# A change to a kernel

A Trainium2 kernel in Tile for eight cores. Each change is traced through the code before it is run; then its result is given, and at the end why.

## The inputs

From the reference program:

~~~python
kernel_name = 'mk_recurrent_d1_jaxref_r8_84aeb4'
~~~

The reference program's inputs, by name, type and shape, before any split over the cores:

~~~text
L0_attn_hidden_states: bfloat16 [4, 512, 512]
L0_attn_W_in: bfloat16 [2048, 512]
L0_attn_conv_w: bfloat16 [1024, 4]
L0_attn_conv_b: bfloat16 [1024]
L0_attn_Wx: bfloat16 [64, 1024]
L0_attn_dt_ln_w: bfloat16 [32]
L0_attn_b_ln_w: bfloat16 [16]
L0_attn_c_ln_w: bfloat16 [16]
L0_attn_Wdt: bfloat16 [1024, 32]
L0_attn_dt_bias: bfloat16 [1024]
L0_attn_A: bfloat16 [1024, 16]
L0_attn_D_param: bfloat16 [1024]
L0_attn_W_out: bfloat16 [512, 1024]
L0_ffn_w_gate: bfloat16 [1376, 512]
L0_ffn_w_up: bfloat16 [1376, 512]
L0_ffn_w_down: bfloat16 [512, 1376]
~~~

## The kernel

This version passes the check below.

~~~python
from concourse import mybir
import concourse.bass as bass
from concourse.libnrt import CoreAddress, get_dma_mask_from_physical
from concourse.replica_groups import logical_to_physical_core_id
AF = mybir.ActivationFunctionType
ALU = mybir.AluOpType
AX = mybir.AxisListType
BF = mybir.dt.bfloat16
F32 = mybir.dt.float32
POOL = mybir.EngineType.Pool
ACT = mybir.EngineType.Activation
G8 = [list(range(8))]
T = 512
H = 512
N = 16
R = 32
DJ = 4
IT = 6
CHUNKS = [(0, 128), (128, 256), (384, 128)]
UGS = [(0, 128), (128, 256), (384, 128)]
EXP_SET = "natural_log_exp_and_others"
SILU_SET = "silu_and_others"
def input_shard_spec():
    return {
        "L0_attn_hidden_states": (("core_a", "core_b"), None, None),
        "L0_attn_conv_w": ("hbm", None),
        "L0_attn_conv_b": ("hbm",),
        "L0_attn_Wx": (None, "hbm"),
        "L0_attn_Wdt": ("hbm", None),
        "L0_attn_dt_bias": ("hbm",),
        "L0_attn_A": ("hbm", None),
        "L0_attn_D_param": ("hbm",),
        "L0_attn_W_out": (None, "hbm"),
        "L0_ffn_w_gate": ("hbm", None),
        "L0_ffn_w_up": ("hbm", None),
        "L0_ffn_w_down": (None, "hbm"),
    }
def _route(arm, r):
    core = arm.logical - arm.logical % 8 + r
    phys = logical_to_physical_core_id(core, arm.node_id_4)
    dst = CoreAddress.from_physical(phys)
    mask = get_dma_mask_from_physical(arm.pa.phys, phys)
    return dict(pid=dst.pnc, routing_id=dst.rid, dma_engine_mask=mask)
def _incs(arm, src, dst):
    base = arm.logical - arm.logical % 8
    a = logical_to_physical_core_id(base + src, arm.node_id_4)
    b = logical_to_physical_core_id(base + dst, arm.node_id_4)
    return bin(get_dma_mask_from_physical(a, b)).count("1")
def kernel(tc, ins, outs):
    nc = tc.nc
    out = outs[0]
    g = {k.replace("L0_attn_", "").replace("L0_ffn_", ""): v for k, v in ins.items()}
    x_d = g["hidden_states"]
    NC_ = len(CHUNKS)
    with (
        tc.sbuf_pool(name="const", bufs=1) as cp,
        tc.sbuf_pool(name="work", bufs=2) as wp,
        tc.sbuf_pool(name="alias", bufs=1) as ap_,
        tc.sbuf_pool(name="hq", bufs=3) as hq,
        tc.psum_pool(name="psb", bufs=2) as psb,
        tc.psum_pool(name="psm", bufs=2) as psm,
        tc.psum_pool(name="psf", bufs=1) as psf,
        tc.psum_pool(name="psy", bufs=1) as psy,
        tc.tile_pool(name="dram", bufs=1, space=bass.MemoryType.DRAM) as dp,
        tc.manual_schedule(engines={ACT}),
    ):
        def C(shape, dt, name):
            return cp.tile(shape, dt, name=name)
        x_sb = ap_.tile([128, 4, H], BF, name="x_sb", tag="a1")
        xv = x_d[0, :, :].rearrange("(b p) h -> p b h", p=128)
        nc.scalar.dma_start(out=x_sb[:, 0, :], in_=xv[:, 0, :])
        nc.scalar.dma_start(out=x_sb[:, 1, :], in_=xv[:, 1, :])
        nc.scalar.preload_act_table_set(EXP_SET)
        nc.scalar.dma_start(out=x_sb[:, 2:4, :], in_=xv[:, 2:4, :])
        def vec4(name, w):
            t = C([128, 4, w], BF, name + "_sb")
            nc.sync.dma_start(out=t[:], in_=g[name][:, :].rearrange("(j p) n -> p j n", p=128))
            return t
        pid = nc.sync.partition_id()
        p = nc.sync.snap(pid % 2)
        wuT = ap_.tile([128, 4, 512], BF, name="wuT", tag="a2")
        wgT = C([128, 4, 512], BF, "wgT")
        wxT = C([128, 4, 64], BF, "wxT")
        woT = C([128, 4, 512], BF, "woT")
        fgT = C([128, 4, 688], BF, "fgT")
        fuT = C([128, 4, 688], BF, "fuT")
        fdT = C([128, IT, 512], BF, "fdT")
        Win = g["W_in"]
        convw_b = vec4("conv_w", 4)
        nc.sync.dma_start_transpose(out=wuT[:], in_=Win[bass.ds(p * 512, 512), :])
        nc.sync.dma_start_transpose(out=wxT[:], in_=g["Wx"][:, :])
        rows = C([1, 512], BF, "rows")
        nc.sync.dma_start(out=rows[:], in_=g["conv_b"][:].rearrange("(o n) -> o n", o=1))
        wdt_b = vec4("Wdt", R)
        wdtT = C([33, 4, 128], BF, "wdtT")
        nc.sync.dma_start(out=wdtT[32:33, :, :], in_=g["dt_bias"][:].rearrange("(o j n) -> o j n", o=1, j=4))
        lnw = C([128, 64], BF, "lnw")
        for nm, o, w in (("dt_ln_w", 0, 32), ("b_ln_w", 32, 16), ("c_ln_w", 48, 16)):
            nc.sync.dma_start(
                out=lnw[:, o:o + w],
                in_=g[nm][:].rearrange("(o n) -> o n", o=1).to_broadcast([128, w]))
        A_b = vec4("A", N)
        D_b = C([128, 4], BF, "D_b")
        nc.sync.dma_start(out=D_b[:], in_=g["D_param"][:].rearrange("(j p) -> p j", p=128))
        xo = C([128, 4, 256], BF, "xo")
        ident = C([128, 128], BF, "ident")
        nc.gpsimd.memset(ident[:], 0.0)
        nc.gpsimd.affine_select(
            out=ident[:], in_=ident[:], compare_op=ALU.not_equal, fill=1.0, base=0,
            pattern=[[-1, 128]], channel_multiplier=1)
        eps5 = C([128, 1], F32, "eps5")
        nc.gpsimd.memset(eps5[:], 1e-5)
        mhalf = C([128, 8], F32, "mhalf")
        nc.gpsimd.memset(mhalf[:], -0.5)
        rinv = C([128, 3], F32, "rinv")
        nc.gpsimd.memset(rinv[:], 1.0 / 16)
        nc.gpsimd.memset(rinv[:, 0:1], 1.0 / 32)
        ones = C([1, 512], BF, "ones")
        nc.gpsimd.memset(ones[:], 1.0)
        uraw = C([128, 4, 3 + T], BF, "uraw")
        nc.gpsimd.memset(uraw[:, :, 0:3], 0.0)
        NA = 6
        LA = 4
        idx16 = C([128, 128, N], BF, "idx16")
        nc.gpsimd.tensor_copy(idx16[:], ident[:].rearrange("p (t o) -> p t o", o=1).to_broadcast([128, 128, N]))
        a_bufs = []
        for i in range(NA):
            t = C([128, 1024], F32, f"abuf{i}")
            tl = CHUNKS[0][1]
            nc.gpsimd.memset(t[:].rearrange("p (n t) -> p n t", t=tl)[:, :, 0:1], 0.0)
            a_bufs.append(t)
        zcol = C([128, 8], F32, "zcol")
        nc.gpsimd.memset(zcol[:], 0.0)
        gath = C([128, 8, 4, 256], BF, "gath")
        last_memset = nc.gpsimd.memset(gath[:].rearrange("p a b c -> p (a b c)").bitcast(F32), 0.0)
        cw_f = C([128, 4, 4], F32, "cw_f")
        nc.vector.tensor_copy(cw_f[:], convw_b[:])
        dconv = ap_.tile([128, 4, 4, 128], BF, name="dconv", tag="a3")
        dD = C([128, 4, 128], BF, "dD")
        A_f = C([128, 4, N], F32, "A_f")
        D_f = C([128, 4], F32, "D_f")
        xnT = C([128, 4, T], BF, "xnT")
        st = C([128, 4, 6], F32, "st")
        mv = C([128, 4, 2], F32, "mv")
        rs = C([128, 4], F32, "rs")
        xn = x_sb
        u = C([128, 4, T], BF, "u")
        gs = C([128, 4, T], BF, "gs")
        fga = C([128, IT, T], BF, "fga")
        delta = C([128, 4, T], F32, "delta")
        diagB = C([128, 4, 128, N], BF, "diagB")
        duT = C([128, 4, 512], BF, "duT")
        Cbc = C([128, N, T], BF, "Cbc")
        ssm_s = C([128, 4, 64], F32, "ssm_s")
        ssm_r = C([128, 4, 64], F32, "ssm_r")
        s_r = C([128, 4, 256], BF, "s_r")
        f_r = C([128, 4, 256], BF, "f_r")
        gsil = C([128, 4, 256], BF, "gsil")
        act = fga
        p0 = C([128, 4, N], BF, "p0")
        a0 = C([128, 4, N], F32, "a0")
        ct_d = dp.tile([N, T], BF, name="ct_d")
        def ln_stage(bl):
            for b in bl:
                nc.vector.bn_stats(st[:, b, :], x_sb[:, b, :])
                nc.vector.bn_aggr(mv[:, b, :], st[:, b, :])
            b0, b1 = bl[0], bl[-1] + 1
            nc.scalar.activation(rs[:, b0:b1], mv[:, b0:b1, 1], AF.Ln, bias=eps5[:])
            nc.scalar.activation(rs[:, b0:b1], rs[:, b0:b1], AF.Exp, scale=-0.5)
            for b in bl:
                nc.vector.tensor_scalar(
                    xn[:, b, :], x_sb[:, b, :], mv[:, b, 0:1], rs[:, b:b + 1],
                    ALU.subtract, ALU.mult)
                pt = psm.tile([128, 4, 128], BF, name="pt", tag="mm")
                for k in range(4):
                    nc.tensor.transpose(pt[:, k, :], xn[:, b, k * 128:(k + 1) * 128], ident[:])
                nc.vector.tensor_copy(xnT[:, :, b * 128:(b + 1) * 128], pt[:])
        def u_stage(t0, tl):
            w = 4 if tl == 128 else 2
            def tile_():
                return psb.tile([128, w, 1024 // w], F32, name="pu", tag="pb")
            for j0 in range(0, 4, w):
                pu = tile_()
                for jj in range(w):
                    j = j0 + jj
                    for k in range(4):
                        nc.tensor.matmul(pu[:, jj, 0:tl], wuT[:, k, j * 128:(j + 1) * 128],
                                         xnT[:, k, t0:t0 + tl], start=k == 0, stop=k == 3)
                nc.vector.tensor_copy(uraw[:, j0:j0 + w, 3 + t0:3 + t0 + tl], pu[:, :, 0:tl])
            for j0 in range(0, 4, w):
                pc = tile_()
                for jj in range(w):
                    j = j0 + jj
                    for k in range(4):
                        nc.tensor.matmul(pc[:, jj, 0:tl], dconv[:, j, k, :],
                                         uraw[:, j, t0 + k:t0 + k + tl], start=k == 0, stop=False)
                    nc.tensor.matmul(pc[:, jj, 0:tl], rows[0:1, j * 128:(j + 1) * 128],
                                     ones[:, 0:tl], start=False, stop=True)
                nc.scalar.activation(u[:, j0:j0 + w, t0:t0 + tl], pc[:, :, 0:tl], AF.Silu)
        fst = {}
        lazy = {}
        def fsb():
            if "f" not in lazy:
                lazy["f"] = ap_.tile([128, 2, 4, 256], BF, name="f_sb", tag="a2")
            return lazy["f"]
        def ssb():
            if "s" not in lazy:
                lazy["s"] = ap_.tile([128, 2, 4, 256], BF, name="s_sb", tag="a3")
            return lazy["s"]
        def u2_mm(t0):
            pu = psf.tile([128, 4, 128], F32, name="pu2", tag="ff")
            for j in range(4):
                for k in range(4):
                    nc.tensor.matmul(pu[:, j, :], wuT[:, k, j * 128:(j + 1) * 128],
                                     xnT[:, k, t0:t0 + 128], start=k == 0, stop=k == 3)
            fst[0] = pu
        def u2_ev(t0):
            nc.scalar.copy(uraw[:, :, 3 + t0:3 + t0 + 128], fst[0][:])
        def conv2_mm(t0):
            pc = psf.tile([128, 4, 128], F32, name="pc2", tag="ff")
            for j in range(4):
                for k in range(4):
                    nc.tensor.matmul(pc[:, j, :], dconv[:, j, k, :],
                                     uraw[:, j, t0 + k:t0 + k + 128], start=k == 0, stop=False)
                nc.tensor.matmul(pc[:, j, :], rows[0:1, j * 128:(j + 1) * 128],
                                 ones[:, 0:128], start=False, stop=True)
            fst[0] = pc
        def conv2_ev(t0):
            nc.scalar.copy(u[:, :, t0:t0 + 128], fst[0][:])
        def ssm_mm(t0, tl):
            nb = tl // 128
            pss = psm.tile([128, 4, 64], F32, name="pss", tag="mm")
            for bb in range(nb):
                for j in range(4):
                    nc.tensor.matmul(pss[:, bb, :], u[:, j, t0 + bb * 128:t0 + (bb + 1) * 128],
                                     wxT[:, j, :], start=j == 0, stop=j == 3)
            b0 = t0 // 128
            nc.vector.tensor_copy(ssm_s[:, b0:b0 + nb, :], pss[:, 0:nb, :])
        def gate_mm(j):
            pg = psf.tile([128, T], F32, name="pg", tag="ff")
            for k in range(4):
                nc.tensor.matmul(pg[:], wgT[:, k, j * 128:(j + 1) * 128], xnT[:, k, :], start=k == 0, stop=k == 3)
            fst[0] = pg
        def gate_ev(j):
            nc.scalar.copy(gs[:, j, :], fst[0][:])
        nst = {}
        def norm_a(c):
            t0, tl = CHUNKS[c]
            b0, nb = t0 // 128, tl // 128
            sm = wp.tile([128, nb, 64], F32, name="sm", tag=f"sm{nb}")
            nc.vector.tensor_add(sm[:], ssm_s[:, b0:b0 + nb, :], ssm_r[:, b0:b0 + nb, :])
            sq = wp.tile([128, nb, 64], F32, name="sq", tag=f"sq{nb}")
            nc.vector.tensor_mul(sq[:], sm[:], sm[:])
            ss = wp.tile([128, nb, 3], F32, name="ss", tag=f"ss{nb}")
            nc.vector.reduce_sum(ss[:, :, 0:1], sq[:, :, 0:32], axis=AX.X)
            nc.vector.reduce_sum(ss[:, :, 1:3], sq[:, :, 32:64].rearrange("p b (g n) -> p b g n", g=2), axis=AX.X)
            nc.vector.tensor_mul(ss[:], ss[:], rinv[:].rearrange("p (o g) -> p o g", o=1).to_broadcast([128, nb, 3]))
            nc.vector.tensor_scalar(ss[:], ss[:], 1e-6, None, ALU.add)
            rr = wp.tile([128, nb, 3], F32, name="rr", tag=f"rr{nb}")
            nc.gpsimd.tensor_tensor(rr[:].rearrange("p b g -> p (b g)"), ss[:].rearrange("p b g -> p (b g)"),
                                    mhalf[:, 0:3 * nb], ALU.pow)
            sw = wp.tile([128, nb, 64], F32, name="sw", tag=f"sw{nb}")
            nc.vector.tensor_mul(sw[:], sm[:], lnw[:].rearrange("p (o g) -> p o g", o=1).to_broadcast([128, nb, 64]))
            nbt = wp.tile([128, nb, 96], BF, name="nb", tag=f"nb{nb}")
            nc.gpsimd.memset(nbt[:, :, 32:64], 1.0)
            nc.vector.tensor_mul(nbt[:, :, 0:32], sw[:, :, 0:32], rr[:, :, 0:1].to_broadcast([128, nb, 32]))
            nc.vector.tensor_mul(nbt[:, :, 64:96].rearrange("p b (g n) -> p b g n", g=2),
                                 sw[:, :, 32:64].rearrange("p b (g n) -> p b g n", g=2),
                                 rr[:, :, 1:3].rearrange("p b (g o) -> p b g o", o=1).to_broadcast([128, nb, 2, 16]))
            ptn = psm.tile([96, nb, 128], BF, name="ptn", tag="mm")
            for bb in range(nb):
                nc.tensor.transpose(ptn[:, bb, :], nbt[:, bb, :], ident[:])
            smT = wp.tile([96, tl], BF, name="smT", tag=f"smT{nb}")
            nc.vector.tensor_copy(smT[:], ptn[:].rearrange("p b t -> p (b t)"))
            nc.sync.dma_start(out=ct_d[:, t0:t0 + tl], in_=smT[80:96, :])
            for h in range(2):
                nc.sync.dma_start(
                    out=Cbc[:, h * 8:h * 8 + 8, t0:t0 + tl],
                    in_=ct_d[h * 8:h * 8 + 8, t0:t0 + tl].rearrange("(o n) t -> o n t", o=1).to_broadcast([128, 8, tl]))
            nst[c] = (nbt, smT)
        def mk_diag(c, bb):
            t0, tl = CHUNKS[c]
            nbt, _ = nst[c]
            nc.vector.tensor_tensor(
                diagB[:, t0 // 128 + bb, :, :], idx16[:],
                nbt[:, bb, 64:80].rearrange("p (o n) -> p o n", o=1).to_broadcast([128, 128, N]),
                ALU.mult)
        zst = {}
        y2 = ap_.tile([128, 4, T], BF, name="y2", tag="a1")
        def nb_z(c, j0):
            t0, tl = CHUNKS[c]
            w = 2 if c == 0 else 512 // tl
            _, smT = nst[c]
            pz = psm.tile([128, w, tl], F32, name="pz", tag="mm")
            for jj in range(w):
                nc.tensor.matmul(pz[:, jj, :], wdtT[:, j0 + jj, :], smT[0:33, :], start=True, stop=True)
            zt = wp.tile([128, 512], F32, name="zt", tag="zt")[:, 0:w * tl].rearrange("p (w t) -> p w t", w=w)
            nc.vector.tensor_scalar(zt, pz[:], 40.0, None, ALU.min)
            zst[c, j0] = (pz, zt)
        def nb_sp(c, j0):
            pz, zt = zst[c, j0]
            nc.scalar.activation(zt, zt, AF.Exp)
            nc.scalar.activation(zt, zt, AF.Ln, bias=1.0)
        def nb_du(c, j0):
            t0, tl = CHUNKS[c]
            w = 2 if c == 0 else 512 // tl
            js = slice(j0, j0 + w)
            pz, zt = zst[c, j0]
            nc.vector.tensor_tensor(delta[:, js, t0:t0 + tl], zt, pz[:], ALU.max)
            du = wp.tile([128, 512], BF, name="du", tag="du")[:, 0:w * tl].rearrange("p (w t) -> p w t", w=w)
            nc.vector.tensor_mul(du, delta[:, js, t0:t0 + tl], u[:, js, t0:t0 + tl])
            zst[c, j0] = du
        def nb_T(c, j0):
            t0, tl = CHUNKS[c]
            w, nb = (2 if c == 0 else 512 // tl), tl // 128
            du = zst[c, j0]
            ptd = psm.tile([128, nb, w, 128], BF, name="ptd", tag="mm")
            for b2 in range(nb):
                for jj in range(w):
                    nc.tensor.transpose(ptd[:, b2, jj, :], du[:, jj, b2 * 128:(b2 + 1) * 128], ident[:])
            zst[c, j0] = ptd
        def nb_ev(c, j0):
            t0, tl = CHUNKS[c]
            b0, w, nb = t0 // 128, (2 if c == 0 else 512 // tl), tl // 128
            ptd = zst[c, j0]
            nc.scalar.copy(duT[:, b0:b0 + nb, j0 * 128:(j0 + w) * 128],
                           ptd[:].rearrange("p b j t -> p b (j t)"))
        def a0_mul(c):
            t0, tl = CHUNKS[c]
            nc.vector.tensor_tensor(a0[:], A_f[:], delta[:, :, t0:t0 + 1].to_broadcast([128, 4, N]), ALU.mult)
        def a0_exp(c):
            nc.scalar.activation(a0[:], a0[:], AF.Exp)
        lay = [CHUNKS[0][1]] * NA
        pyt = psy.tile([128, 512], F32, name="pyt")
        order = [(c, j, gr) for c, (t0, tl) in enumerate(CHUNKS) for j in range(4) for gr in range(N * tl // 1024)]
        ngrp = len(order)
        first = {c: order.index((c, 0, 0)) for c in range(NC_)}
        first[NC_] = ngrp
        pbs, hs, qs = {}, {}, {}
        def gparams(gi):
            c, j, gr = order[gi]
            t0, tl = CHUNKS[c]
            G = 1024 // tl
            return c, j, gr, t0, tl, G, gr * G
        def g_exps(gi):
            c, j, gr, t0, tl, G, n0 = gparams(gi)
            k = gi % NA
            at = a_bufs[k][:].rearrange("p (n t) -> p n t", t=tl)
            if lay[k] != tl:
                lay[k] = tl
                nc.scalar.activation(at[:, :, 0:1], zcol[:, 0:G].rearrange("p (g o) -> p g o", o=1), AF.Copy)
            for i in range(G):
                nc.scalar.activation(at[:, i, 1:tl], delta[:, j, t0 + 1:t0 + tl], AF.Exp,
                                     scale=A_f[:, j, n0 + i:n0 + i + 1])
        def g_b(gi):
            c, j, gr, t0, tl, G, n0 = gparams(gi)
            b0, nb = t0 // 128, tl // 128
            pb = psb.tile([128, G, tl], F32, name="pb", tag="pb")
            per = 512 // tl
            for np_ in range(2):
                s0 = np_ * per
                for bb in range(nb):
                    nc.tensor.matmul(
                        pb[:, s0:s0 + per, bb * 128:(bb + 1) * 128],
                        duT[:, b0 + bb, j * 128:(j + 1) * 128],
                        diagB[:, b0 + bb, :, n0 + s0:n0 + s0 + per].rearrange("p t n -> p n t"),
                        start=True, stop=True)
                if c > 0:
                    nc.tensor.matmul(pb[:, s0:s0 + per, 0], ident[:],
                                     p0[:, j, n0 + s0:n0 + s0 + per],
                                     start=False, stop=True, skip_group_check=True)
            pbs[gi] = pb
        def g_scan(gi):
            c, j, gr, t0, tl, G, n0 = gparams(gi)
            h = hq.tile([128, G, tl], BF, name="h", tag="h")
            nc.vector.tensor_tensor_scan(
                h[:].rearrange("p n t -> p (n t)"), a_bufs[gi % NA][:],
                pbs.pop(gi)[:].rearrange("p n t -> p (n t)"), 0.0, ALU.mult, ALU.add)
            hs[gi] = h
        def g_carry(gi):
            c, j, gr, t0, tl, G, n0 = gparams(gi)
            if c + 1 < NC_:
                nc.gpsimd.tensor_copy(p0[:, j, n0:n0 + G], hs[gi][:, :, tl - 1])
        def g_q(gi, eng):
            c, j, gr, t0, tl, G, n0 = gparams(gi)
            q = hq.tile([128, G, tl], BF, name="q", tag="q")
            h = hs.pop(gi)
            qs[gi] = q
            return eng.tensor_tensor(q[:], h[:], Cbc[:, n0:n0 + G, t0:t0 + tl], ALU.mult)
        def py_of(gi):
            c, j, gr, t0, tl, G, n0 = gparams(gi)
            return pyt[:, (j % 2) * 256:(j % 2) * 256 + tl]
        def g_sum(gi):
            c, j, gr, t0, tl, G, n0 = gparams(gi)
            py = py_of(gi)
            if gr == 0:
                nc.tensor.matmul(py, dD[:, j, :], u[:, j, t0:t0 + tl], start=True, stop=False)
            q = qs.pop(gi)
            for i in range(G):
                nc.tensor.matmul(py, ident[:], q[:, i, :], start=False, stop=n0 + i == N - 1)
        def g_y(gi):
            c, j, gr, t0, tl, G, n0 = gparams(gi)
            if n0 + G == N:
                ys = y2[:, j, t0:t0 + tl]
                if c == NC_ - 1:
                    nc.vector.tensor_mul(ys, py_of(gi), gs[:, j, t0:t0 + tl])
                else:
                    nc.scalar.copy(ys, py_of(gi))
        def carry(c, j):
            nc.gpsimd.tensor_tensor(p0[:, j, :], p0[:, j, :], a0[:, j, :], ALU.mult)
        def gating(c):
            t0, tl = CHUNKS[c]
            if c != NC_ - 1:
                nc.vector.tensor_mul(y2[:, :, t0:t0 + tl], y2[:, :, t0:t0 + tl], gs[:, :, t0:t0 + tl])
        ost = {}
        def op_mm(b, j0, j1):
            if j0 == 0:
                ost[b] = psm.tile([128, 512], F32, name="po", tag="mm")
            for j in range(j0, j1):
                nc.tensor.matmul(ost[b][:], y2[:, j, b * 128:(b + 1) * 128], woT[:, j, :],
                                 start=j == 0, stop=j == 3)
        def op_ev(b):
            nc.scalar.copy(ssb()[:, :, b, :], ost.pop(b)[:].rearrange("p (f h) -> p f h", f=2))
        def ffn_gate(it):
            i0 = it * 128 if it < 5 else 560
            pg = psf.tile([128, T], F32, name="fg", tag="ff")
            for k in range(4):
                nc.tensor.matmul(pg[:], fgT[:, k, i0:i0 + 128], xnT[:, k, :], start=k == 0, stop=k == 3)
            fst[0] = pg
        def ffn_gate_ev(it):
            nc.scalar.copy(fga[:, it, :], fst[0][:])
        def silus():
            nc.scalar.preload_act_table_set(SILU_SET)
            t0, tl = UGS[-1]
            nc.scalar.activation(u[:, :, t0:T], u[:, :, t0:T], AF.Silu)
            nc.scalar.activation(gs[:], gs[:], AF.Silu)
            for hh in range(2):
                s = slice(hh * 3, hh * 3 + 3)
                nc.scalar.activation(fga[:, s, :], fga[:, s, :], AF.Silu)
            nc.scalar.preload_act_table_set(EXP_SET)
        def ffn_up(it):
            i0 = it * 128 if it < 5 else 560
            pu = psf.tile([128, T], F32, name="fu", tag="ff")
            for k in range(4):
                nc.tensor.matmul(pu[:], fuT[:, k, i0:i0 + 128], xnT[:, k, :], start=k == 0, stop=k == 3)
            fst[0] = pu
        def ffn_up_ev(it):
            nc.vector.tensor_mul(act[:, it, :], fst[0][:], fga[:, it, :])
        def ffn_down(b):
            pd = psf.tile([128, 512], F32, name="pd", tag="ff")
            for it in range(IT):
                nc.tensor.matmul(pd[:], act[:, it, b * 128:(b + 1) * 128], fdT[:, it, :],
                                 start=it == 0, stop=it == IT - 1)
            fst[0] = pd
        def ffn_down_ev(b):
            nc.scalar.copy(fsb()[:, :, b, :], fst[0][:].rearrange("p (f h) -> p f h", f=2))
        def send_peer(cc, dst, src, sem):
            for arm in tc.SwitchCoreId([POOL], n=128):
                me = arm.logical % 8
                cc.remote_dma(dst, src, remote_sem=cc.sems[sem], **_route(arm, me ^ 1))
            cc.wait_inc(cc.sems[sem], 16, acquire=[dst], expected_ns=1500)
        def late_weights():
            nc.sync.dma_start_transpose(out=wgT[:], in_=Win[bass.ds(p * 512 + 1024, 512), :])
            nc.sync.dma_start_transpose(out=fgT[:], in_=g["w_gate"][:, :])
            nc.sync.dma_start_transpose(out=fuT[:], in_=g["w_up"][:, :])
            for half in range(2):
                o0 = p * 256 if half == 0 else 256 - p * 256
                nc.sync.dma_start_transpose(
                    out=fdT[:, 0:5, half * 256:(half + 1) * 256],
                    in_=g["w_down"][bass.ds(o0, 256), 0:640])
                nc.sync.dma_start_transpose(
                    out=fdT[:, 5:6, half * 256:(half + 1) * 256],
                    in_=g["w_down"][bass.ds(o0, 256), 560:688])
                nc.sync.dma_start_transpose(
                    out=woT[:, :, half * 256:(half + 1) * 256],
                    in_=g["W_out"][bass.ds(o0, 256), :])
            nc.gpsimd.memset(fdT[0:80, 5, :], 0.0)
            nc.sync.dma_start(
                out=xo[:], in_=x_d[0, :, bass.ds(p * 256, 256)].rearrange("(b p) h -> p b h", p=128))
        warm = psf.tile([128, 512], F32, name="warm", tag="ff")
        for i in range(52):
            nc.tensor.matmul(warm[:, 0:128], ident[:], ident[:], start=True, stop=True)
        nbu = UGS[0][1] // 128
        ln_stage(list(range(nbu)))
        for j in range(4):
            for k in range(4):
                if j < 3:
                    nc.vector.tensor_scalar(dconv[:, j, k, :], ident[:], cw_f[:, j, k:k + 1], None, ALU.mult)
                else:
                    nc.scalar.mul(dconv[:, j, k, :], ident[:], cw_f[:, j, k:k + 1])
        for b in range(nbu, 4):
            ln_stage([b])
        nc.scalar.preload_act_table_set(SILU_SET)
        def pin(ins, behind):
            tc.add_manual_dep(ins, behind.ins.name, mybir.DependencyInfo(
                mybir.DependencyClass.NoSync, mybir.DependencyReason.DATA), reason="order")
        b1, b2 = nbu, UGS[-1][0] // 128
        with tc.collective(replica_groups=G8, alternate_barrier_sems=True, shared_outs=[ssm_r[:]], sems=2) as cc:
            pin(cc.barrier_signals[0], last_memset)
            u_stage(*UGS[0])
            ssm_mm(*UGS[0])
            send_peer(cc, ssm_r[:, 0:b1, :], ssm_s[:, 0:b1, :], 0)
            ptw = psm.tile([128, 4, 128], BF, name="ptw", tag="mm")
            for j in range(4):
                nc.tensor.transpose(ptw[0:32, j, :], wdt_b[:, j, :], ident[:])
            nc.vector.tensor_copy(wdtT[0:32, :, :], ptw[0:32, :, :])
            norm_a(0)
            u_stage(*UGS[1])
            ssm_mm(*UGS[1])
            send_peer(cc, ssm_r[:, b1:b2, :], ssm_s[:, b1:b2, :], 1)
        late_weights()
        nc.vector.tensor_copy(A_f[:], A_b[:])
        nc.vector.tensor_copy(D_f[:], D_b[:])
        for j in range(4):
            nc.vector.tensor_scalar(dD[:, j, :], ident[:], D_f[:, j:j + 1], None, ALU.mult)
        nc.scalar.preload_act_table_set(EXP_SET)
        for j0 in (0, 2):
            nb_z(0, j0)
        for j0 in (0, 2):
            nb_sp(0, j0)
        for j0 in (0, 2):
            nb_du(0, j0)
            nb_T(0, j0)
            nb_ev(0, j0)
            if j0 == 0:
                mk_diag(0, 0)
        pre, post = {}, {}
        def P(i, f, *a):
            pre.setdefault(i, []).append((f, a))
        def Q(i, f, *a):
            post.setdefault(i, []).append((f, a))
        def run(d, i):
            for f, a in d.pop(i, []):
                f(*a)
        def slot(i, g_end=ngrp):
            run(pre, i)
            if 0 <= i - 2 < ngrp:
                g_sum(i - 2)
            if 0 <= i - 3 < ngrp:
                g_y(i - 3)
            if i + 1 < ngrp:
                g_b(i + 1)
            if i + LA < ngrp:
                g_exps(i + LA)
            if i < ngrp:
                g_scan(i)
            r = None
            if 0 <= i - 1 < ngrp:
                g_carry(i - 1)
                r = g_q(i - 1, nc.gpsimd)
            run(post, i)
            return r
        t2 = UGS[-1][0]
        for a_, i in ((0, 0), (2, 1)):
            Q(i, nb_z, 1, a_)
            P(i + 1, nb_sp, 1, a_)
            Q(i + 1 + (a_ > 0), nb_du, 1, a_)
            Q(i + 2 + (a_ > 0), nb_T, 1, a_)
            P(i + 3 + (a_ > 0), nb_ev, 1, a_)
        Q(3, a0_mul, 1)
        P(5, a0_exp, 1)
        Q(4, mk_diag, 1, 0)
        Q(5, mk_diag, 1, 1)
        Q(2, u2_mm, t2)
        P(3, u2_ev, t2)
        Q(3, conv2_mm, t2)
        P(4, conv2_ev, t2)
        for j in range(4):
            Q(4 + j, gate_mm, j)
            P(5 + j, gate_ev, j)
        for it in range(IT):
            Q(8 + it, ffn_gate, it)
            P(9 + it, ffn_gate_ev, it)
        S2 = 14
        P(S2, silus)
        Q(S2 + 1, ssm_mm, *UGS[-1])
        for it in range(IT):
            Q(S2 + 1 + it, ffn_up, it)
            Q(S2 + 2 + it, ffn_up_ev, it)
        for b in range(4):
            Q(S2 + 8 + b, ffn_down, b)
            P(S2 + 9 + b, ffn_down_ev, b)
        Q(first[1] - 2, carry, 1, 0)
        man = tc.manual_schedule(engines={POOL, mybir.EngineType.PE, mybir.EngineType.DVE})
        with man:
            g_b(0)
            for gi in range(LA):
                g_exps(gi)
            norm_a(1)
            for gi in range(7):
                slot(gi)
            lastq = slot(7)
            with tc.collective(replica_groups=G8, alternate_barrier_sems=True, shared_outs=[s_r[:], f_r[:], gath[:], ssm_r[:, 3:4, :]], sems=2 + 2 * NC_) as cc:
                def f_exchange():
                    send_peer(cc, f_r[:], fsb()[:, 1, :, :], 0)
                def f_sum():
                    nc.vector.tensor_add(gsil[:], fsb()[:, 0, :, :], f_r[:])
                def f_silu():
                    nc.scalar.preload_act_table_set(SILU_SET)
                    nc.scalar.activation(gsil[:], gsil[:], AF.Silu)
                def s_send(c):
                    t0, tl = CHUNKS[c]
                    bs = slice(t0 // 128, (t0 + tl) // 128)
                    send_peer(cc, s_r[:, bs, :], ssb()[:, 1, bs, :], 2 + c)
                def comb(c):
                    t0, tl = CHUNKS[c]
                    bs = slice(t0 // 128, (t0 + tl) // 128)
                    nbk = tl // 128
                    t1 = wp.tile([128, nbk, 256], BF, name="t1", tag=f"t1{nbk}")
                    nc.vector.tensor_add(t1[:], ssb()[:, 0, bs, :], s_r[:, bs, :])
                    nc.vector.tensor_mul(t1[:], t1[:], gsil[:, bs, :])
                    nc.vector.tensor_add(gath[:, 0, bs, :], t1[:], xo[:, bs, :])
                def gsend(c):
                    t0, tl = CHUNKS[c]
                    bs = slice(t0 // 128, (t0 + tl) // 128)
                    for arm in tc.SwitchCoreId([POOL], n=128):
                        me = arm.logical % 8
                        if me != 0:
                            cc.remote_dma(gath[:, me, bs, :],
                                          gath[:, 0, bs, :], remote_sem=cc.sems[2 + NC_ + c], **_route(arm, 0))
                        else:
                            n = sum(_incs(arm, r, 0) for r in range(1, 8))
                            cc.wait_inc(cc.sems[2 + NC_ + c], n, acquire=[gath[:, 1:8, bs, :]], expected_ns=3000)
                    ov = out[:, t0:t0 + tl, :].rearrange("b (k p) (f h) -> p b f k h", p=128, f=2)
                    if tl == 128:
                        for h in range(4):
                            (nc.scalar if c == NC_ - 1 and h % 2 else nc.sync).dma_start(
                                out=out[h, t0:t0 + 128, :].rearrange("p (f h) -> p f h", f=2),
                                in_=gath[:, 2 * h:2 * h + 2, t0 // 128, :])
                    else:
                        for r in range(8):
                            nc.sync.dma_start(out=ov[:, r // 2, r % 2, :, :], in_=gath[:, r, bs, :])
                def ssm_last():
                    send_peer(cc, ssm_r[:, 3:4, :], ssm_s[:, 3:4, :], 1)
                Q(S2 + 2, ssm_last)
                Q(S2 + 4, norm_a, 2)
                Q(S2 + 4, mk_diag, 2, 0)
                Q(S2 + 4, nb_z, 2, 0)
                P(S2 + 5, nb_sp, 2, 0)
                Q(S2 + 5, nb_du, 2, 0)
                Q(S2 + 5, a0_mul, 2)
                Q(S2 + 6, nb_T, 2, 0)
                P(S2 + 7, nb_ev, 2, 0)
                P(S2 + 7, a0_exp, 2)
                for c in range(1, NC_):
                    gpj = N * CHUNKS[c][1] // 1024
                    for j in range(4):
                        if first[c] + j * gpj - 2 >= 8:
                            Q(first[c] + j * gpj - 2, carry, c, j)
                Q(S2 + 2, gating, 0)
                Q(S2 + 3, op_mm, 0, 0, 4)
                P(S2 + 4, op_ev, 0)
                Q(S2 + 5, s_send, 0)
                Q(S2 + 12, f_exchange)
                Q(S2 + 13, f_sum)
                P(S2 + 15, f_silu)
                e1 = first[2]
                Q(e1 + 2, gating, 1)
                Q(e1 + 3, op_mm, 1, 0, 4)
                P(e1 + 4, op_ev, 1)
                Q(e1 + 4, op_mm, 2, 0, 4)
                P(e1 + 5, op_ev, 2)
                Q(e1 + 5, s_send, 1)
                Q(S2 + 15, comb, 0)
                Q(S2 + 16, gsend, 0)
                for gi in range(8, ngrp):
                    slot(gi)
                g_q(ngrp - 1, nc.vector)
                g_y(ngrp - 3)
                g_sum(ngrp - 2)
                op_mm(3, 0, 3)
                g_sum(ngrp - 1)
                g_y(ngrp - 1)
                op_mm(3, 3, 4)
                op_ev(3)
                s_send(2)
                comb(1)
                gsend(1)
                comb(2)
                gsend(2)
~~~

## The check

Each version is built for the chip and then run in the instruction-level simulator with its race detector on. The run must end, and the outputs must be finite and agree with the reference within bounds. A version can fail by a data race, a semaphore race, a deadlock, NaN or inf, wrong values, a read of memory that it has not written, or a refusal by the build. The simulator fills memory that was never written with NaN and refuses most reads of bytes that still belong to an earlier tile. Tile gives a tile its slot at its first write; tiles of one tag take their slots in the order in which the code first writes them, while other ready work may be reordered; a deadlock over slots is found when the kernel is built. The race detector takes semaphore waits and drains, with what follows from them, as order. Queue order serves between TensorE's matmuls and transposes, except in the row-tile case below; on another engine it does not order a compute instruction's write after an earlier compute instruction's read, whatever the distance. It also counts as data races, when nothing orders them, two engines on one PSUM bank and 32-partition quadrant, reads included; two matmuls from different row tiles of one tiling mode into one bank and quadrant; and two Pool instructions in which different Q7 cores both read or both write the same 16 partitions, the cores being counted from each operand's start partition. A wait on an engine's compute instruction covers its earlier compute instructions. Most reads of SBUF or PSUM bytes last written under another tensor's name are refused, padding included.

## Change 1, to the kernel above

~~~diff
--- before.py
+++ after.py
@@ -69,6 +69,8 @@
         x_sb = ap_.tile([128, 4, H], BF, name="x_sb", tag="a1")
         xv = x_d[0, :, :].rearrange("(b p) h -> p b h", p=128)
         nc.scalar.dma_start(out=x_sb[:, 0, :], in_=xv[:, 0, :])
+        convw_b = C([128, 4, 4], BF, "convw_b")
+        nc.scalar.dma_start(out=convw_b[:], in_=g["conv_w"][:, :].rearrange("(j p) n -> p j n", p=128))
         nc.scalar.dma_start(out=x_sb[:, 1, :], in_=xv[:, 1, :])
         nc.scalar.preload_act_table_set(EXP_SET)
         nc.scalar.dma_start(out=x_sb[:, 2:4, :], in_=xv[:, 2:4, :])
@@ -86,7 +88,6 @@
         fuT = C([128, 4, 688], BF, "fuT")
         fdT = C([128, IT, 512], BF, "fdT")
         Win = g["W_in"]
-        convw_b = vec4("conv_w", 4)
         nc.sync.dma_start_transpose(out=wuT[:], in_=Win[bass.ds(p * 512, 512), :])
         nc.sync.dma_start_transpose(out=wxT[:], in_=g["Wx"][:, :])
         rows = C([1, 512], BF, "rows")
@@ -134,7 +135,6 @@
         gath = C([128, 8, 4, 256], BF, "gath")
         last_memset = nc.gpsimd.memset(gath[:].rearrange("p a b c -> p (a b c)").bitcast(F32), 0.0)
         cw_f = C([128, 4, 4], F32, "cw_f")
-        nc.vector.tensor_copy(cw_f[:], convw_b[:])
         dconv = ap_.tile([128, 4, 4, 128], BF, name="dconv", tag="a3")
         dD = C([128, 4, 128], BF, "dD")
         A_f = C([128, 4, N], F32, "A_f")
@@ -160,43 +160,46 @@
         p0 = C([128, 4, N], BF, "p0")
         a0 = C([128, 4, N], F32, "a0")
         ct_d = dp.tile([N, T], BF, name="ct_d")
-        def ln_stage(bl):
-            for b in bl:
-                nc.vector.bn_stats(st[:, b, :], x_sb[:, b, :])
-                nc.vector.bn_aggr(mv[:, b, :], st[:, b, :])
-            b0, b1 = bl[0], bl[-1] + 1
-            nc.scalar.activation(rs[:, b0:b1], mv[:, b0:b1, 1], AF.Ln, bias=eps5[:])
-            nc.scalar.activation(rs[:, b0:b1], rs[:, b0:b1], AF.Exp, scale=-0.5)
-            for b in bl:
-                nc.vector.tensor_scalar(
-                    xn[:, b, :], x_sb[:, b, :], mv[:, b, 0:1], rs[:, b:b + 1],
-                    ALU.subtract, ALU.mult)
-                pt = psm.tile([128, 4, 128], BF, name="pt", tag="mm")
+        def ln_a(b):
+            nc.vector.bn_stats(st[:, b, :], x_sb[:, b, :])
+            nc.vector.bn_aggr(mv[:, b, :], st[:, b, :])
+            nc.scalar.activation(rs[:, b:b + 1], mv[:, b, 1:2], AF.Ln, bias=eps5[:])
+            nc.scalar.activation(rs[:, b:b + 1], rs[:, b:b + 1], AF.Exp, scale=-0.5)
+        lst = {}
+        def ln_x(b):
+            nc.vector.tensor_scalar(
+                xn[:, b, :], x_sb[:, b, :], mv[:, b, 0:1], rs[:, b:b + 1],
+                ALU.subtract, ALU.mult)
+        def ln_t(b):
+            pt = psm.tile([128, 4, 128], BF, name="pt", tag="mm")
+            for k in range(4):
+                nc.tensor.transpose(pt[:, k, :], xn[:, b, k * 128:(k + 1) * 128], ident[:])
+            lst[b] = pt
+        def ln_e(b):
+            nc.vector.tensor_copy(xnT[:, :, b * 128:(b + 1) * 128], lst[b][:])
+        def u_mm(t0, tl, j0):
+            w = 4 if tl == 128 else 2
+            pu = psb.tile([128, w, 1024 // w], F32, name="pu", tag="pb")
+            for jj in range(w):
+                j = j0 + jj
                 for k in range(4):
-                    nc.tensor.transpose(pt[:, k, :], xn[:, b, k * 128:(k + 1) * 128], ident[:])
-                nc.vector.tensor_copy(xnT[:, :, b * 128:(b + 1) * 128], pt[:])
-        def u_stage(t0, tl):
+                    nc.tensor.matmul(pu[:, jj, 0:tl], wuT[:, k, j * 128:(j + 1) * 128],
+                                     xnT[:, k, t0:t0 + tl], start=k == 0, stop=k == 3)
+            lst["u", j0] = pu
+        def u_ev(t0, tl, j0):
             w = 4 if tl == 128 else 2
-            def tile_():
-                return psb.tile([128, w, 1024 // w], F32, name="pu", tag="pb")
-            for j0 in range(0, 4, w):
-                pu = tile_()
-                for jj in range(w):
-                    j = j0 + jj
-                    for k in range(4):
-                        nc.tensor.matmul(pu[:, jj, 0:tl], wuT[:, k, j * 128:(j + 1) * 128],
-                                         xnT[:, k, t0:t0 + tl], start=k == 0, stop=k == 3)
-                nc.vector.tensor_copy(uraw[:, j0:j0 + w, 3 + t0:3 + t0 + tl], pu[:, :, 0:tl])
-            for j0 in range(0, 4, w):
-                pc = tile_()
-                for jj in range(w):
-                    j = j0 + jj
-                    for k in range(4):
-                        nc.tensor.matmul(pc[:, jj, 0:tl], dconv[:, j, k, :],
-                                         uraw[:, j, t0 + k:t0 + k + tl], start=k == 0, stop=False)
-                    nc.tensor.matmul(pc[:, jj, 0:tl], rows[0:1, j * 128:(j + 1) * 128],
-                                     ones[:, 0:tl], start=False, stop=True)
-                nc.scalar.activation(u[:, j0:j0 + w, t0:t0 + tl], pc[:, :, 0:tl], AF.Silu)
+            nc.vector.tensor_copy(uraw[:, j0:j0 + w, 3 + t0:3 + t0 + tl], lst["u", j0][:, :, 0:tl])
+        def c_mm(t0, tl, j0):
+            w = 4 if tl == 128 else 2
+            pc = psb.tile([128, w, 1024 // w], F32, name="pu", tag="pb")
+            for jj in range(w):
+                j = j0 + jj
+                for k in range(4):
+                    nc.tensor.matmul(pc[:, jj, 0:tl], dconv[:, j, k, :],
+                                     uraw[:, j, t0 + k:t0 + k + tl], start=k == 0, stop=False)
+                nc.tensor.matmul(pc[:, jj, 0:tl], rows[0:1, j * 128:(j + 1) * 128],
+                                 ones[:, 0:tl], start=False, stop=True)
+            nc.scalar.activation(u[:, j0:j0 + w, t0:t0 + tl], pc[:, :, 0:tl], AF.Silu)
         fst = {}
         lazy = {}
         def fsb():
@@ -229,7 +232,7 @@
             nc.scalar.copy(u[:, :, t0:t0 + 128], fst[0][:])
         def ssm_mm(t0, tl):
             nb = tl // 128
-            pss = psm.tile([128, 4, 64], F32, name="pss", tag="mm")
+            pss = psf.tile([128, 4, 64], F32, name="pss", tag="ff")
             for bb in range(nb):
                 for j in range(4):
                     nc.tensor.matmul(pss[:, bb, :], u[:, j, t0 + bb * 128:t0 + (bb + 1) * 128],
@@ -477,45 +480,66 @@
             nc.gpsimd.memset(fdT[0:80, 5, :], 0.0)
             nc.sync.dma_start(
                 out=xo[:], in_=x_d[0, :, bass.ds(p * 256, 256)].rearrange("(b p) h -> p b h", p=128))
+        def pin(ins, behind):
+            tc.add_manual_dep(ins, behind.ins.name, mybir.DependencyInfo(
+                mybir.DependencyClass.NoSync, mybir.DependencyReason.DATA), reason="order")
+        def dconv_v(j):
+            for k in range(4):
+                nc.vector.tensor_scalar(dconv[:, j, k, :], ident[:], cw_f[:, j, k:k + 1], None, ALU.mult)
+        b1, b2 = UGS[0][1] // 128, UGS[-1][0] // 128
+        early = tc.manual_schedule(engines={mybir.EngineType.PE, mybir.EngineType.DVE})
+        early.__enter__()
         warm = psf.tile([128, 512], F32, name="warm", tag="ff")
         for i in range(52):
             nc.tensor.matmul(warm[:, 0:128], ident[:], ident[:], start=True, stop=True)
-        nbu = UGS[0][1] // 128
-        ln_stage(list(range(nbu)))
-        for j in range(4):
-            for k in range(4):
-                if j < 3:
-                    nc.vector.tensor_scalar(dconv[:, j, k, :], ident[:], cw_f[:, j, k:k + 1], None, ALU.mult)
-                else:
-                    nc.scalar.mul(dconv[:, j, k, :], ident[:], cw_f[:, j, k:k + 1])
-        for b in range(nbu, 4):
-            ln_stage([b])
+        ln_a(0)
+        nc.vector.tensor_copy(cw_f[:], convw_b[:])
+        dconv_v(0)
+        for k in range(4):
+            nc.scalar.mul(dconv[:, 3, k, :], ident[:], cw_f[:, 3, k:k + 1])
+        ln_x(0)
+        ln_t(0)
+        dconv_v(1)
+        ln_e(0)
+        ln_a(1)
+        u_mm(*UGS[0], 0)
+        dconv_v(2)
+        ln_x(1)
+        ln_t(1)
+        ln_a(2)
+        u_ev(*UGS[0], 0)
+        ln_e(1)
+        ln_x(2)
+        ln_a(3)
         nc.scalar.preload_act_table_set(SILU_SET)
-        def pin(ins, behind):
-            tc.add_manual_dep(ins, behind.ins.name, mybir.DependencyInfo(
-                mybir.DependencyClass.NoSync, mybir.DependencyReason.DATA), reason="order")
-        b1, b2 = nbu, UGS[-1][0] // 128
         with tc.collective(replica_groups=G8, alternate_barrier_sems=True, shared_outs=[ssm_r[:]], sems=2) as cc:
             pin(cc.barrier_signals[0], last_memset)
-            u_stage(*UGS[0])
+            c_mm(*UGS[0], 0)
+            ln_t(2)
+            ln_e(2)
+            ln_x(3)
             ssm_mm(*UGS[0])
             send_peer(cc, ssm_r[:, 0:b1, :], ssm_s[:, 0:b1, :], 0)
+            u_mm(*UGS[1], 0)
+            u_ev(*UGS[1], 0)
+            u_mm(*UGS[1], 2)
+            u_ev(*UGS[1], 2)
+            ln_t(3)
+            ln_e(3)
             ptw = psm.tile([128, 4, 128], BF, name="ptw", tag="mm")
             for j in range(4):
                 nc.tensor.transpose(ptw[0:32, j, :], wdt_b[:, j, :], ident[:])
             nc.vector.tensor_copy(wdtT[0:32, :, :], ptw[0:32, :, :])
+            nc.vector.tensor_copy(A_f[:], A_b[:])
+            c_mm(*UGS[1], 0)
             norm_a(0)
-            u_stage(*UGS[1])
+            nb_z(0, 0)
+            nb_z(0, 2)
+            c_mm(*UGS[1], 2)
+            nc.scalar.preload_act_table_set(EXP_SET)
             ssm_mm(*UGS[1])
             send_peer(cc, ssm_r[:, b1:b2, :], ssm_s[:, b1:b2, :], 1)
         late_weights()
-        nc.vector.tensor_copy(A_f[:], A_b[:])
-        nc.vector.tensor_copy(D_f[:], D_b[:])
-        for j in range(4):
-            nc.vector.tensor_scalar(dD[:, j, :], ident[:], D_f[:, j:j + 1], None, ALU.mult)
-        nc.scalar.preload_act_table_set(EXP_SET)
-        for j0 in (0, 2):
-            nb_z(0, j0)
         for j0 in (0, 2):
             nb_sp(0, j0)
         for j0 in (0, 2):
@@ -524,6 +548,10 @@
             nb_ev(0, j0)
             if j0 == 0:
                 mk_diag(0, 0)
+        nc.vector.tensor_copy(D_f[:], D_b[:])
+        for j in range(4):
+            nc.vector.tensor_scalar(dD[:, j, :], ident[:], D_f[:, j:j + 1], None, ALU.mult)
+        early.__exit__(None, None, None)
         pre, post = {}, {}
         def P(i, f, *a):
             pre.setdefault(i, []).append((f, a))
@@ -661,20 +689,20 @@
                 Q(e1 + 4, op_mm, 2, 0, 4)
                 P(e1 + 5, op_ev, 2)
                 Q(e1 + 5, s_send, 1)
+                Q(e1 + 6, comb, 1)
+                Q(e1 + 7, gsend, 1)
                 Q(S2 + 15, comb, 0)
                 Q(S2 + 16, gsend, 0)
                 for gi in range(8, ngrp):
                     slot(gi)
                 g_q(ngrp - 1, nc.vector)
                 g_y(ngrp - 3)
+                op_mm(3, 0, 3)
                 g_sum(ngrp - 2)
-                op_mm(3, 0, 3)
                 g_sum(ngrp - 1)
                 g_y(ngrp - 1)
                 op_mm(3, 3, 4)
                 op_ev(3)
                 s_send(2)
-                comb(1)
-                gsend(1)
                 comb(2)
                 gsend(2)
~~~

### Trace

1. Hunks in order.
   - `convw_b` becomes a `C` tile, loaded on the ACT queue between the x block 0 and block 1 loads. The Sync load goes.
   - The `cw_f` copy moves after `ln_a(0)`.
   - `ln_stage` and `u_stage` split into `ln_a/ln_x/ln_t/ln_e` and `u_mm/u_ev/c_mm`, with the same tags "mm" and "pb".
   - `pss` moves from `psm` "mm" (2 slots) to `psf` "ff" (1 slot).
   - The prologue becomes hand-ordered for PE and DVE through `early`; `nb_z(0, ·)`, the `A_f` copy and the EXP preload move inside the first collective; `D_f` and `dD` move behind `nb_ev`.
   - `comb(1)` and `gsend(1)` move to slots e1+6 and e1+7; `op_mm(3, 0, 3)` moves ahead of `g_sum(ngrp - 2)`.

2. First bytes of `convw_b`: `nc.scalar.dma_start(out=convw_b[:], ...)` fills all of [128,4,4] under that name. The only reader is `nc.vector.tensor_copy(cw_f[:], convw_b[:])`, later in the code, so Tile records the edge. The Trainium skill's DMA page puts plain loads on SP or ACT. `cw_f` then precedes `dconv_v(0)` and the four `nc.scalar.mul`. No removed name is still called: `nbu` is replaced in `b1, b2`, giving 1 and 3.

3. Does the fixed order on ACT, DVE and PE close a cycle?
   - ACT: Ln/Exp for block 0, four muls, Ln/Exp for blocks 1, 2, 3, SILU preload, Silu three times, EXP preload, `nb_sp`.
   - DVE: stats 0, `cw_f`, `dconv` 0, `ln_x(0)`, `dconv` 1, `ln_e(0)`, stats 1, `dconv` 2, `ln_x(1)`, stats 2, `u_ev`, `ln_e(1)`, `ln_x(2)`, stats 3, `ln_e(2)`, `ln_x(3)`, ssm copy, two `u_ev`, `ln_e(3)`.
   - PE: warm, t0, u0, t1, c0, t2, ssm0, u(1,0), u(1,2), t3, ptw, c(1,0), ptn, two pz, c(1,2), ssm1.
   
   `ln_x(0)` waits for ACT Exp 0, which waits only for stats 0. The ACT muls wait for `cw_f`, ahead of any DVE wait on Exp 1. `u_ev` waits for u0, which waits for `ln_e(0)`. `ln_e(1)` waits for t1, behind u0 and needing `ln_x(1)`, already earlier on DVE. `c_mm` waits for `u_ev` and `dconv`, all earlier. Every wait points backward.

4. "mm" slots, two: pt0 A, pt1 B, pt2 A after `ln_e(0)`, pt3 B after `ln_e(1)`, ptw A after `ln_e(2)`, ptn B after `ln_e(3)`, pz(0,0) A after the `wdtT` copy, pz(0,2) B after the `smT` copy. Both pz tiles live until `nb_du`. Does anything of tag "mm" first write between? `c_mm(*UGS[1], 2)` takes "pb" and `ssm_mm` now takes "ff", so no. `nb_T(0,0)` takes A after `nb_du(0,0)`, the line above it.

5. "pb", two slots: pu0 A, pc0 B, pu(1,0) A after `u_ev`, pu(1,2) B after Silu 0, pc(1,0) A and pc(1,2) B after their `u_ev`. `lst["u", 0]` is overwritten by `u_mm(*UGS[1], 0)` only after `u_ev(*UGS[0], 0)` used it.

6. "ff", one slot: warm, pss0, pss1, then `pu2` at slot 2. pss0 is released by its DVE copy. At slot 15, can `ssm_mm(384,128)` collide with the FFN tiles? The previous tile, `ffn_gate(5)` of Q(13), is read at P(14). Q(15) lists `ssm_mm` before `ffn_up(0)`, so pss is copied and then `fu` is written; `fst[0]` is untouched by `ssm_mm`. Q(16) has `ffn_up_ev(0)` before `ffn_up(1)`. pss is 4·64·4 = 1024 bytes, inside one bank; only written columns are read. The bb groups run one after another, each with `start=j == 0`; by the skill's PSUM page a start clears bits, not data, so finished groups stay.

7. Data order in the convolution. `u_mm(*UGS[1], ·)` reads xnT columns 128..383; `ln_e(1)` and `ln_e(2)` precede it in code. `c_mm` for that group reads uraw from column 128, that is t = 125..127 as well, written by `u_ev(*UGS[0], 0)`; columns 0..2 come from the Pool memset. `dconv` j=3 comes from ACT, 0..2 from DVE, all before the first `c_mm`.

8. First collective. `norm_a(0)` on DVE reads `ssm_r[:, 0:1]`, acquired by Pool's `wait_inc` on sem 0. The peer's send depends on its ssm0 copy, ahead of its own `norm_a(0)`, and not on that `norm_a(0)`, so no pair waits on each other. `ssm_s[:, 1:3]` is copied after `nb_z` and sent on sem 1; neither core needs it before sending. `nb_z` reads `wdtT` rows 0..31 from the copy and row 32 from the DMA, both earlier.

9. Tail. Groups are 8, 16 and 8, so ngrp = 32 and e1 = 24. `s_send(1)` is at 29, `comb(1)` at 30 ahead of `gsend(0)`, `gsend(1)` at 31; all these slots run. `comb(0)` at 29 precedes `gsend(0)`. `comb(1)` needs `gsil` (P(29)), `xo`, and s_r blocks 1..2 acquired at 29; `op_ev(2)` at P(29) precedes that send.

10. Cross-core wait: core 0 on Pool waits in `gsend(0)`, then `gsend(1)`, and only afterwards sends `s_send(2)`. Does core 1 need that send before its own `gsend(1)`? Core 1's Pool order is `s_send(1)`, `gsend(0)`, `gsend(1)`, `s_send(2)`; its `comb(1)` needs only core 0's `s_send(1)`, issued at slot 29. Closed. Sems are distinct: 3 for the pair, 5, 6 and 7 for the gathers. `g_q(30)` precedes `gsend(1)` on Pool.

11. `op_mm(3, 0, 3)` reads y2 for j = 0..2, columns 384..511. Group 29 is (2, j=2, gr=1); its `g_sum` ran in slot 31 and `g_y(ngrp - 3)` stands just above. Its "po" bank is not `pyt`'s, so `g_sum(30)`'s start leaves the open group's bits alone. j=3 follows `g_y(31)`.

12. `A_f` is copied before `g_exps`, and `dD` before the first `g_sum`. The two schedules do not overlap: `early.__exit__` comes before `man`. A collective under manual PE/DVE order is a small residual risk at the build. The riskiest new access is the one-slot `pss` beside the FFN tiles, closed by `Q(S2 + 1, ssm_mm, ...)` standing before `ffn_up`. The forecast is a pass.

Verdict before the run: it passes the check (chance of passing: 83 in 100).

### Result

The version passed the check.

## Why change 1 passed

A near version deadlocked:

~~~text
concourse.bass_interp.DeadlockException: Deadlock detected!
Tile pss_598 (needed by I-599, InstMatmult from kernel.py::238) is waiting for a slot of tag 'mm' of pool 'psm' (bufs=2); all of that tag's slots are held by pz_575, pz_580.
If the tiles on a line above must be live at the same time, raise bufs= for their tag or give some of them another tag.
Core 0, ins I-600, InstMatmult from kernel.py::238 deadlocked waiting for instruction I-599, InstMatmult from kernel.py::238 to start in instruction I-600
Core 0, ins I-601, InstMatmult from kernel.py::238 deadlocked waiting for instruction I-600, InstMatmult from kernel.py::238 to start in instruction I-601
[cut]
~~~

From that version to this one:

~~~diff
--- before.py
+++ after.py
@@ -233,5 +233,5 @@
         def ssm_mm(t0, tl):
             nb = tl // 128
-            pss = psm.tile([128, 4, 64], F32, name="pss", tag="mm")
+            pss = psf.tile([128, 4, 64], F32, name="pss", tag="ff")
             for bb in range(nb):
                 for j in range(4):
~~~

The most fragile place is the second `ssm_mm` call, `ssm_mm(*UGS[1])`. Change 1 put `nb_z(0, 0)` and `nb_z(0, 2)` ahead of it, and each `pz` of `psm` tag "mm" (bufs=2) stays live until its `nb_du` reads it: `nc.vector.tensor_tensor(delta[:, js, t0:t0 + tl], zt, pz[:], ALU.max)`. From then on both slots of "mm" are taken.

The line that keeps it right is `pss = psf.tile([128, 4, 64], F32, name="pss", tag="ff")`. With `pss` in "mm", the near version shows the outcome: `pss_598`, needed by I-599, waits while all slots are held by `pz_575, pz_580`. The call is the `UGS[1]` one: it is the next `ssm_mm` after `nb_z(0, 0)` and `nb_z(0, 2)`, while the `UGS[0]` one precedes both in code order. The slots cannot come free, because `early` fixes DVE order: `nc.vector.tensor_copy(ssm_s[:, b0:b0 + nb, :], pss[:, 0:nb, :])` stands before both `nb_du`. `pss` waits for `nb_du`, which waits behind the copy of `pss`.

In the kernel before the change `pss` was also in "mm", but `nb_z(0, j0)` came after the second `ssm_mm`, which protected it. In "ff" the earlier tile is pss of `UGS[0]`, already copied out. At slot 15 `ffn_gate_ev(5)` has run in P(14), and `ssm_mm` is queued before `ffn_up(0)`. The rule comes from the message and Tile's slot order.

On a chip. No chip run of this version is shown, and a pass in the simulator leaves that open.

The trace in hindsight. The forecast was right. Step 4 decided it, by listing the "mm" tiles and noting "`ssm_mm` now takes "ff"" between the two pz writes and `nb_du`; step 6 then cleared the one "ff" slot. Step 8 is false in "acquired by Pool's `wait_inc`": the call executes nothing on Pool; the DVE reader of `ssm_r` waits. Step 10 is false in "core 0 on Pool waits in `gsend(0)`, then `gsend(1)`": Pool is not held, and the later readers of `gath` wait. Step 10 is also false in "needs only core 0's `s_send(1)`": `comb(1)` reads `gsil` as well, which needs core 0's `f_exchange`, issued earlier, at slot 26. Step 3 is false in "waits only for stats 0": the Ln before that Exp also reads `eps5`, which a Pool memset writes. None of these changes the conclusion. The recounted numbers hold (groups 8, 16, 8; e1 = 24; 1024 bytes; semaphores 3, 5, 6, 7). Step 12's doubt about a collective under manual PE and DVE order was largely answered before the run: in the kernel before the change, which passed, the second collective already stands inside `with man:`, which orders both engines.

To carry over. When tiles of a shared PSUM tag are first written earlier than before under a fixed engine order, list that tag's live tiles at each later allocation, and check that the reads freeing a slot do not stand behind a read of the new tile on the same engine.
